# A change to a kernel

A Trainium2 kernel in raw Bass. Each change is traced through the code before it is run; then its result is given, and at the end why.

## The inputs

From the reference program:

~~~python
kernel_name = 'mk_flamingo_gated_d2_seqx_r8_682f0c'
~~~

The reference program's inputs, by name, type and shape:

~~~text
x: float32 [8, 128, 256]
ctx_2048: float32 [8, 128, 256]
g_xattn: float32 [2]
g_ffn: float32 [2]
L0_ffn_base_W: float32 [256, 256]
L0_ffn_router_W: float32 [32, 256]
L0_ffn_A: float32 [64, 256]
L0_ffn_B: float32 [256, 64]
L0_ffn_biases: float32 [64]
L1_xattn_ssm_kernel: float32 [16, 256]
L1_xattn_D: float32 [16]
L1_ffn_W1: float32 [8, 256, 512]
L1_ffn_b1: float32 [8, 512]
L1_ffn_W2: float32 [8, 512, 512]
L1_ffn_b2: float32 [8, 512]
L1_ffn_W3: float32 [8, 512, 256]
L1_ffn_b3: float32 [8, 256]
L1_ffn_Wg: float32 [256, 8]
L1_ffn_bg: float32 [8]
~~~

## The kernel

This version passes the check below. Parts that the changes do not touch are left out, as marked.

~~~python
from contextlib import ExitStack
import concourse.bass as bass
from concourse import mybir
F32 = mybir.dt.float32
F32R = mybir.dt.float32r
BF16 = mybir.dt.bfloat16
I32 = mybir.dt.int32
U32 = mybir.dt.uint32
ALU = mybir.AluOpType
ACT = mybir.ActivationFunctionType
AX = mybir.AxisListType
P = 128
EPS = 1e-5
MASKED = -1e30
TAKEN = -3e38
def flamingo_two_layers(nc, x, ctx_2048, ctx_t, ctx_t_rev, g_xattn, g_ffn, lora_w, lora_bt, lora_biases,
                        ssm_kernel, ssm_d, w1, w2, w3, b1, b2, b3, wg, bg, head_halves, out):
    NB, S, DM = x.shape
    assert S == P and DM == 2 * P
    NH, HD = 16, DM // 16
    G = 4
    NG = NH // G
    NR = lora_biases.shape[0]
    NRT = NR // 2
    TOP = 8
    CH = ssm_d.shape[0]
    CD = P // CH
    L = DM
    NE, _, HF = w1.shape
    KF = HF // P
    NT = (2 * NB * S - NE) // P + NE
    SCALING = 2
    OH = 32
    sorted_x = nc.dram_tensor("sorted_x", [NT * P, DM], F32, kind="Internal").ap()
    sorted_y = nc.dram_tensor("sorted_y", [NT * P, DM], F32, kind="Internal").ap()
    kernels = nc.dram_tensor("kernels", [CH, P - 1 + L], F32, kind="Internal").ap()
    with ExitStack() as ctx:
        def sb(name, shape, dt=F32):
            return ctx.enter_context(nc.sbuf_tensor(name, shape, dt))
        def sem(name):
            return ctx.enter_context(nc.semaphore(name))
        X = sb("X", [P, NB, DM])
        HN = sb("HN", [P, NB, DM])
# ... lines 44 to 50 left out
        anti = sb("anti", [P, P])
        causal = sb("causal", [P, G, P], BF16)
        before = sb("before", [P, P], BF16)
        ones = sb("ones", [P, P], BF16)
        halves = sb("halves", [P, 2])
        gates = sb("gates", [P, 4])
# ... lines 57 to 104 left out
        HT = sb("HT", [P, NB, 2, P])
        with ExitStack() as room:
            def sa(name, shape, dt=F32):
                return room.enter_context(nc.sbuf_tensor(name, shape, dt))
            C = sa("C", [P, NB, DM])
# ... lines 110 to 121 left out
        with ExitStack() as room:
            def sl(name, shape, dt=F32):
                return room.enter_context(nc.sbuf_tensor(name, shape, dt))
            LW = sl("LW", [P, 2, NRT + NR + DM])
            LB = sl("LB", [NR, DM])
# ... lines 127 to 135 left out
        with ExitStack() as room:
            def sc_(name, shape, dt=F32):
                return room.enter_context(nc.sbuf_tensor(name, shape, dt))
            kp = sc_("kp", [CH, P - 1 + L])
            dcol = sc_("dcol", [CH, 1])
            CT = sc_("CT", [P, 2, NB, P])
            QT = sc_("QT", [P, 2, NB, P])
            us = [sc_(f"us{p}", [P, L]) for p in range(2)]
            kv = [sc_(f"kv{p}", [P, 2, NB, CD * CD]) for p in range(2)]
            z = [sc_(f"z{p}", [P, NB, CD * CD]) for p in range(4)]
            YO = sc_("YO", [P, 2, NB, P])
        xg = [sb(f"xg{p}", [P, DM]) for p in range(2)]
        xh = [sb(f"xh{p}", [P, 2, P], F32R) for p in range(2)]
        xl = [sb(f"xl{p}", [P, 2, P], F32R) for p in range(2)]
        a1 = [sb(f"a1{p}", [P, HF]) for p in range(2)]
        a2 = [sb(f"a2{p}", [P, HF]) for p in range(2)]
        h1h = sb("h1h", [P, KF, P], F32R)
        h1l = sb("h1l", [P, KF, P], F32R)
        h2h = sb("h2h", [P, KF, P], F32R)
        h2l = sb("h2l", [P, KF, P], F32R)
        yt = [sb(f"yt{p}", [P, DM]) for p in range(2)]
        gy = [sb(f"gy{p}", [P, 2, DM]) for p in range(2)]
        bank = [ctx.enter_context(nc.psum_tensor(f"bank{i}", [P, 512], F32)) for i in range(8)]
        loaded_x = sem("loaded_x")
        loaded_c = sem("loaded_c")
        loaded_ct = [sem("loaded_ct0"), sem("loaded_ct1")]
        loaded_small = sem("loaded_small")
        loaded_lora = sem("loaded_lora")
        loaded_ctx_rev = sem("loaded_ctx_rev")
        loaded_bias = sem("loaded_bias")
        loaded_b2 = sem("loaded_b2")
        loaded_u = [sem("loaded_u0"), sem("loaded_u1")]
        loaded_w = [sem("loaded_w1"), sem("loaded_w2"), sem("loaded_w3")]
        cleared = sem("cleared")
        consts = sem("consts")
        pool_step = sem("pool_step")
        dve_step = sem("dve_step")
        tanh_done = sem("tanh_done")
        var_done = sem("var_done")
        rstd_done = sem("rstd_done")
        xn_done = sem("xn_done")
        q_turned = sem("q_turned")
        qh_done = sem("qh_done")
        va_done = sem("va_done")
        scores_done = sem("scores_done")
        max_done = sem("max_done")
        shifted = sem("shifted")
        out_step = sem("out_step")
        probs_done = sem("probs_done")
        p_turned = sem("p_turned")
        pt_done = sem("pt_done")
        pv_done = sem("pv_done")
        os_done = sem("os_done")
        o_turned = sem("o_turned")
        attn_done = sem("attn_done")
        stats_done = sem("stats_done")
        normed = sem("normed")
        h_turned = sem("h_turned")
        ht_done = sem("ht_done")
        routed = sem("routed")
        sig_done = sem("sig_done")
        gated = sem("gated")
        g_turned = sem("g_turned")
        mgt_done = sem("mgt_done")
        ffn_done = sem("ffn_done")
        x2_done = sem("x2_done")
        kv_done = sem("kv_done")
        conv_done = sem("conv_done")
        z_done = sem("z_done")
        yo_done = sem("yo_done")
        y_turned = sem("y_turned")
        x3_done = sem("x3_done")
        logits_done = sem("logits_done")
        gexp_done = sem("gexp_done")
        gshift_done = sem("gshift_done")
        chosen_done = sem("chosen_done")
        counted = sem("counted")
        slots_done = sem("slots_done")
        plan_done = sem("plan_done")
        scattered = sem("scattered")
        loaded_xg = [sem("loaded_xg0"), sem("loaded_xg1")]
        x_turned = sem("x_turned")
        xh_done = sem("xh_done")
        xl_done = sem("xl_done")
        l1_done = sem("l1_done")
        l2_done = sem("l2_done")
        l3_done = sem("l3_done")
        a1_done = sem("a1_done")
        a2_done = sem("a2_done")
        g1_done = sem("g1_done")
        g2_done = sem("g2_done")
        h1_turned = sem("h1_turned")
        h2_turned = sem("h2_turned")
        h1h_done = sem("h1h_done")
        h1l_done = sem("h1l_done")
        h2h_done = sem("h2h_done")
        h2l_done = sem("h2l_done")
        y_done = sem("y_done")
        stored_y = [sem("stored_y0"), sem("stored_y1")]
        kernel_row = sem("kernel_row")
        kernels_stored = sem("kernels_stored")
        split_w = [sem("split_w1"), sem("split_w2"), sem("split_w3")]
        gathered = [sem("gathered0"), sem("gathered1")]
        final_done = sem("final_done")
        stored_out = [sem("stored_out0"), sem("stored_out1")]
        CREDIT = 8
        by_dve = (xn_done, shifted, attn_done, z_done, a1_done, a2_done, xl_done, h1l_done, h2l_done, y_done, final_done)
        by_act = (os_done, qh_done, probs_done, pt_done, g1_done, g2_done, xh_done, h1h_done, h2h_done)
        by_pe = (o_turned, q_turned, scores_done, p_turned, pv_done, conv_done, l1_done, l2_done, l3_done, x_turned,
                 h1_turned, h2_turned)
        by_pool = (va_done, kv_done)
        ringed = {s.name for s in by_dve + by_act + by_pe + by_pool}
        def of(s, n):
            assert s.name in ringed
            return n + CREDIT
        def give_credit(eng, sems):
            for s in sems:
                eng.sem_inc(s, CREDIT)
        GROUPS = NB * NG
        def run_groups(eng, step):
            for t in range(-NG, NG):
                step(t, t % (2 * NG), t // NG)
            with eng.Fori(0, (NB - 2) // 2) as i:
                for q in range(NG, 3 * NG):
                    step(i * 2 * NG + q, q % (2 * NG), i * 2 + q // NG)
            for t in range(GROUPS - NG, GROUPS + NG + 1):
                step(t, t % (2 * NG), t // NG)
        def within(t, n):
            return not isinstance(t, int) or 0 <= t < n
        FULL = 1
        PAIRS = (NT - 4) // 2
        def run_steps(eng, step):
            for t in range(-4, FULL):
                step(t, t % 2, t // 2)
            with eng.Fori(0, PAIRS) as i:
                for q in range(FULL, FULL + 2):
                    step(i * 2 + q, q % 2, i + q // 2)
            for t in range(FULL + 2 * PAIRS, NT + 1):
                step(t, t % 2, t // 2)
        def exists(t):
            return not isinstance(t, int) or 0 <= t < NT
        block = ctx.enter_context(nc.Block())
        def to_all(ap, n):
            return bass.AP(ap.tensor, ap.offset, [[0, P], [1, n]])
        N_SMALL = 7
        N_CLEAR = -(-NT * DM // 2048)
        @block.sync
        def _(sp):
            sp.dma_start(X[:, :, :], x.rearrange("b p d -> p b d")).then_inc(loaded_x, 16)
            sp.dma_start(halves[:, :], head_halves).then_inc(loaded_small, 16)
            sp.dma_start(gates[:, 0:2], to_all(g_xattn, 2)).then_inc(loaded_small, 16)
            sp.dma_start(gates[:, 2:4], to_all(g_ffn, 2)).then_inc(loaded_small, 16)
            sp.dma_start(C[:, :, :], ctx_2048.rearrange("b p d -> p b d")).then_inc(loaded_c, 16)
            sp.dma_start(lbias[:, :], to_all(lora_biases, NR)).then_inc(loaded_small, 16)
            sp.dma_start(bgb[:, :], to_all(bg, NE)).then_inc(loaded_small, 16)
            sp.dma_start(wg_sb[:, :, :], wg.rearrange("(c p) n -> p c n", p=P)).then_inc(loaded_small, 16)
            sp.dma_start(LB[:, :], lora_bt).then_inc(loaded_small, 16)
            with sp.Fori(0, NB // 2) as i:
                for p in range(2):
                    sp.wait_ge(scores_done, of(scores_done, i * 2 * NG + (p * NG - NG)))
                    src = ctx_t[bass.ds(2 * i + p, 1), :, :].rearrange("o (c p) s -> p (o c) s", p=P)
                    sp.dma_start(ct[p][:, :, :], src).then_inc(loaded_ct[p], 16)
            sp.dma_start(LW[:, :, :], lora_w.rearrange("(c p) n -> p c n", p=P)).then_inc(loaded_lora, 16)
            for b in range(NB):
                sp.dma_start(CT[:, :, b, :], ctx_t_rev[b].rearrange("(c p) s -> p c s", p=P)).then_inc(loaded_ctx_rev, 16)
            sp.wait_ge(consts, 1)
            sp.dma_start(kp[:, P - 1:P - 1 + L], ssm_kernel).then_inc(kernel_row, 16)
            sp.dma_start(dcol[:, :], ssm_d.rearrange("(h o) -> h o", o=1)).then_inc(kernel_row, 16)
            rows = sorted_x.rearrange("(t p) d -> p t d", p=P)
            for t in range(0, NT, 2048 // DM):
                n = min(2048 // DM, NT - t)
                sp.dma_start(rows[:, t:t + n, :], zeros[:, 0:n * DM].rearrange("p (t d) -> p t d", d=DM)).then_inc(cleared, 16)
            sp.dma_start(B1[:, :], to_all(b1, NE * HF)).then_inc(loaded_bias, 16)
            sp.dma_start(B3[:, :], to_all(b3, NE * DM)).then_inc(loaded_bias, 16)
            sp.wait_ge(kernel_row, 33)
            sp.dma_start(kernels, kp[:, :]).then_inc(kernels_stored, 16)
            sp.wait_ge(kernels_stored, 16)
            with sp.Fori(0, CH // 2) as i:
                for p in range(2):
                    sp.wait_ge(conv_done, of(conv_done, i * 4 + (2 * p - 2)))
                    src = bass.AP(kernels.tensor, (2 * i + p) * (P - 1 + L), [[1, P], [1, L]])
                    sp.dma_start(us[p][:, :], src).then_inc(loaded_u[p], 16)
            sp.wait_ge(scattered, 16 * 2 * NB)
            def step(t, par, half):
                if exists(t + 4):
                    sp.wait_ge(x_turned, of(x_turned, t + 3))
                    sp.dma_start(xg[par][:, :], sorted_x[bass.ts(t + 4, P), :]).then_inc(loaded_xg[par], 16)
                if exists(t - 1):
                    sp.wait_ge(y_done, of(y_done, t))
                    sp.dma_start(sorted_y[bass.ts(t - 1, P), :], yt[1 - par][:, :]).then_inc(stored_y[1 - par], 16)
            run_steps(sp, step)
            for b in range(NB):
                sp.wait_ge(final_done, of(final_done, b + 1))
                sp.dma_start(out[b], X[:, b, :]).then_inc(stored_out[b % 2], 16)
            for p in range(2):
                sp.wait_ge(stored_out[p], 16 * NB // 2)
        @block.gpsimd
        def _(pool):
            give_credit(pool, by_pool)
            n_after = [0]
            def after(ins):
                n_after[0] += 1
                ins.then_inc(pool_step, 1)
                pool.wait_ge(pool_step, n_after[0])
            pool.memset(kp[:, :], 0.0)
            pool.memset(zeros[:, :], 0.0).then_inc(consts, 1)
            pool.memset(minus_half[:, :], -0.5)
            pool.memset(onesr[:, :], 1.0)
            pool.memset(ident[:, :], 0.0)
            pool.memset(identb[:, :], 0.0)
            pool.memset(causal[:, :, :], 0.0)
            pool.memset(ones[:, :], 1.0)
            for p in range(2):
                pool.memset(va[p][:, :, HD:OH], 0.0)
            after(pool.memset(before[:, :], 1.0))
            for p in range(2):
                pool.memset(va[p][:, :, HD:HD + 1], 1.0)
            pool.affine_select(out=ident[:, :], in_=ident[:, :], compare_op=ALU.not_equal, fill=1.0, base=0,
                               pattern=[[-1, P]], channel_multiplier=1)
            pool.affine_select(out=identb[:, :], in_=identb[:, :], compare_op=ALU.not_equal, fill=1.0, base=0,
                               pattern=[[-1, P]], channel_multiplier=1)
            pool.affine_select(out=causal[:, :, :], in_=causal[:, :, :], compare_op=ALU.is_ge, fill=MASKED, base=0,
                               pattern=[[0, G], [-1, P]], channel_multiplier=1)
            pool.affine_select(out=before[:, :], in_=before[:, :], compare_op=ALU.is_gt, fill=0.0, base=0,
                               pattern=[[1, P]], channel_multiplier=-1)
            pool.iota(iota8[:, :], pattern=[[1, NE]], base=0, channel_multiplier=0)
            pool.iota(iota_rows[:, :], pattern=[[P, NE]], base=0, channel_multiplier=0)
            pool.iota(iotat[:, :], pattern=[[1, 32]], base=-3, channel_multiplier=0).then_inc(consts, 1)
            for raw, w, loaded in ((raw1, w1, loaded_w[0]), (raw2, w2, loaded_w[1]), (raw3, w3, loaded_w[2])):
                pool.dma_start(raw[:, :, :], w[0].rearrange("(c p) n -> p c n", p=P)).then_inc(loaded, 16)
            norms = [0]
            def inverse_deviation():
                for half in range(2):
                    norms[0] += 1
                    tiles = slice(half * NB // 2, (half + 1) * NB // 2)
                    pool.wait_ge(var_done, norms[0])
                    pool.tensor_tensor(rstd[:, tiles], ve[:, tiles], minus_half[:, tiles], ALU.pow).then_inc(rstd_done, 1)
            inverse_deviation()
            parts = ((raw1, s1h, s1l, loaded_w[0], split_w[0]), (raw2, s2h, s2l, loaded_w[1], split_w[1]),
                     (raw3, s3h, s3l, loaded_w[2], split_w[2]))
            def split(e, k):
                raw, high, low, loaded, done = parts[k]
                pool.wait_ge(loaded, (e + 1) * 16)
                pool.tensor_scalar(high[:, e % 2, :, :], raw[:, :, :], 1.0, 1.0, ALU.mult, ALU.mult).then_inc(done, 1)
                pool.wait_ge(done, 2 * e + 1)
                pool.tensor_tensor(low[:, e % 2, :, :], raw[:, :, :], high[:, e % 2, :, :].bitcast(F32),
                                   ALU.subtract).then_inc(done, 1)
                if e + 1 < NE:
                    pool.wait_ge(done, 2 * e + 2)
                    pool.dma_start(raw[:, :, :], (w1, w2, w3)[k][e + 1].rearrange("(c p) n -> p c n", p=P)).then_inc(loaded, 16)
            def values(i, p):
                pool.wait_ge(pv_done, of(pv_done, i * 2 * NG + (p * NG - NG)))
                pool.wait_ge(loaded_c, 16)
                src = C[:, bass.ds(2 * i + p, 1), :].rearrange("p o (h d) -> p (o h) d", d=HD)
                pool.tensor_copy(va[p][:, :, 0:HD], src).then_inc(va_done, 1)
            for p in range(2):
                values(0, p)
            for e in range(2):
                split(e, 0)
                split(e, 2)
            with pool.Fori(1, NB // 2) as i:
                for p in range(2):
                    values(i, p)
            pool.wait_ge(kernel_row, 32)
            pool.tensor_tensor(kp[:, P - 1:P], kp[:, P - 1:P], dcol[:, :], ALU.add).then_inc(kernel_row, 1)
            inverse_deviation()
            def products(i, p):
                pool.wait_ge(conv_done, of(conv_done, i * 4 + (2 * p - 2)))
                for c in range(2):
                    kk = CT[:, c, :, bass.ds((2 * i + p) * CD, CD)]
                    o = kv[p][:, c, :, :].rearrange("p b (i j) -> p b i j", j=CD)
                    shape = [P, NB, CD, CD]
                    pool.tensor_tensor(o, kk.unsqueeze(3).broadcast_to(shape), kk.unsqueeze(2).broadcast_to(shape),
                                       ALU.mult).then_inc(kv_done, 1)
            split(0, 1)
            pool.wait_ge(loaded_ctx_rev, 16 * NB)
            for p in range(2):
                products(0, p)
            split(1, 1)
            inverse_deviation()
            with pool.Fori(1, CH // 2) as i:
                for p in range(2):
                    products(i, p)
            inverse_deviation()
            pool.wait_ge(cleared, 16 * N_CLEAR)
            pool.wait_ge(slots_done, 1)
            for b in range(NB):
                for k in range(2):
                    pool.indirect_dma_start(out=sorted_x, out_offset=bass.IndirectOffsetOnAxis(ap=slot2[:, k, b:b + 1], axis=0),
                                            in_=HN[:, b, :], in_offset=None).then_inc(scattered, 16)
            pool.wait_ge(plan_done, 1)
            for e in range(2, NE):
                last = pool.value_load(tiles_to_i[0:1, e - 2:e - 1], min_val=1, max_val=NT)
                for k, passed in enumerate((l1_done, l2_done, l3_done)):
                    pool.wait_ge(passed, of(passed, last))
                    pool.tensor_tensor(pace[:, :], onesr[:, 0:1], onesr[:, 0:1], ALU.mult)
                    split(e, k)
            for p in range(2):
                pool.wait_ge(stored_y[p], 16 * ((NT + 1 - p) // 2))
            for b in range(NB):
                pool.wait_ge(final_done, of(final_done, b - 1))
                for k in range(2):
                    pool.indirect_dma_start(out=gy[b % 2][:, k, :], out_offset=None, in_=sorted_y,
                                            in_offset=bass.IndirectOffsetOnAxis(ap=slot2[:, k, b:b + 1], axis=0)
                                            ).then_inc(gathered[b % 2], 16)
        @block.tensor
        def _(pe):
            give_credit(pe, by_pe)
            TQ, TO, SB, PTB, OB = bank[0], bank[1], bank[2:4], bank[4:6], bank[6:8]
            pe.wait_ge(consts, 2)
            def step(t, n, b):
                p, r = n // NG, n % NG
                if r == 1 and within(b + 1, NB):
                    pe.wait_ge(xn_done, of(xn_done, b + 2))
                    pe.wait_ge(qh_done, of(qh_done, b * 2 + 2))
                    for c in range(2):
                        last = pe.transpose(TQ[:, c * P:(c + 1) * P], xn[1 - p][:, c * P:(c + 1) * P], ident[:, :])
                    last.then_inc(q_turned, 1)
                if within(t, GROUPS):
                    if r == 0:
                        pe.wait_ge(loaded_ct[p], 16 * (b // 2 + 1) if isinstance(b, int) else b * 8 + (16 - 8 * p))
                        pe.wait_ge(qh_done, of(qh_done, b * 2 + 2))
                    pe.wait_ge(shifted, of(shifted, t - 1))
                    o = SB[n % 2]
                    pe.matmul(o[:, :], identb[:, :], causal[:, :, :].rearrange("p g k -> p (g k)"), start=True, stop=False,
                              skip_group_check=True)
                    for j in range(G):
                        c, odd = j // 2, j % 2
                        last = pe.matmul(o[:, j * P:(j + 1) * P], qh[p][odd][32 * r:32 * r + 32, c, :],
                                         ct[p][32 * r:32 * r + 32, c, :], start=False, stop=(j == G - 1), skip_group_check=True)
                    last.then_inc(scores_done, 1)
                if within(t - 2, GROUPS):
                    pe.wait_ge(probs_done, of(probs_done, t - 1))
                    pe.wait_ge(pt_done, of(pt_done, t - 3))
                    for j in range(G):
                        last = pe.transpose(PTB[n % 2][:, j * P:(j + 1) * P], pr[n % 2][:, j, :], ident[:, :])
                    last.then_inc(p_turned, 1)
                if within(t - 3, GROUPS):
                    m = (n - 3) % (2 * NG)
                    pm, rm = m // NG, m % NG
                    if rm == 0:
                        pe.wait_ge(va_done, of(va_done, b + 1))
                        pe.wait_ge(os_done, of(os_done, b - 1))
                    pe.wait_ge(pt_done, of(pt_done, t - 2))
                    for j in range(G):
                        h = 8 * (j // 2) + 2 * rm + j % 2
                        last = pe.matmul(OB[pm][32 * j:32 * j + 32, rm * P:(rm + 1) * P], va[pm][:, h, :], pt[m % 2][:, j, :],
                                         start=True, stop=True, skip_group_check=True)
                    last.then_inc(pv_done, 1)
                if r == 3 and within(b - 1, NB):
                    pe.wait_ge(os_done, of(os_done, b))
                    pe.wait_ge(attn_done, of(attn_done, b - 1))
                    for k in range(NG):
                        last = pe.transpose(TO[:, k * P:(k + 1) * P], os_[:, k, :], ident[:, :])
                    last.then_inc(o_turned, 1)
            run_groups(pe, step)
            pairs = [0]
            def turn_norm(banks):
                first = 2 * pairs[0]
                for b in range(NB):
                    pe.wait_ge(normed, first + b + 1)
                    if b >= 4 and b % 2 == 0:
                        pe.wait_ge(ht_done, pairs[0] - 1)
                    for c in range(2):
                        last = pe.transpose(banks[(b // 2) % 2][:, (2 * (b % 2) + c) * P:(2 * (b % 2) + c + 1) * P],
                                            HN[:, b, c * P:(c + 1) * P], ident[:, :])
                    if b % 2:
                        pairs[0] += 1
                        last.then_inc(h_turned, 1)
            turn_norm(bank[0:2])
            pe.wait_ge(loaded_lora, 16)
            pe.wait_ge(loaded_small, 16 * N_SMALL)
            pe.wait_ge(attn_done, of(attn_done, NB))
            NW = NRT + NR
            for b in range(NB):
                if b % 2 == 0:
                    pe.wait_ge(ht_done, b // 2 + 1)
                for c in range(2):
                    last = pe.matmul(bank[2 + b // 4][:, (b % 4) * P:(b % 4) * P + NW], HT[:, b, c, :], LW[:, c, 0:NW],
                                     start=(c == 0), stop=(c == 1), skip_group_check=True)
                if b % 4 == 3:
                    last.then_inc(routed, 1)
            for b in range(NB):
                o = bank[4 + b // 2][:, (b % 2) * DM:(b % 2 + 1) * DM]
                for c in range(2):
                    pe.matmul(o, HT[:, b, c, :], LW[:, c, NW:NW + DM], start=(b % 2 == 0 and c == 0), stop=False,
                              skip_group_check=True)
            for b in range(NB):
                pe.wait_ge(gated, b + 1)
# ... lines 525 to 527 left out
            for b in range(NB):
                o = bank[4 + b // 2][:, (b % 2) * DM:(b % 2 + 1) * DM]
                if b % 4 == 0:
                    pe.wait_ge(mgt_done, b // 4 + 1)
                last = pe.matmul(o, mgT[:, b, :], LB[:, :], start=False, stop=True, skip_group_check=True)
                if b % 2:
                    last.then_inc(ffn_done, 1)
            YB = bank[2:6]
            def convolve(i, p):
                pe.wait_ge(loaded_u[p], i * 16 + 16)
                for c in range(2):
# ... lines 539 to 543 left out
                    if c == 0:
                        last = pe.matmul(o, us[p][:, 0:P], rhs[:, 0, :], start=True, stop=True)
                    else:
                        pe.matmul(o, us[p][:, P:2 * P], rhs[:, 0, :], start=True, stop=False)
                        last = pe.matmul(o, us[p][:, 0:P], rhs[:, 1, :], start=False, stop=True)
                    last.then_inc(conv_done, 1)
            convolve(0, 0)
            pe.wait_ge(x2_done, NB // 2)
            convolve(0, 1)
            turn_norm(bank[0:2])
            with pe.Fori(1, CH // 2) as i:
                for p in range(2):
                    convolve(i, p)
            pe.wait_ge(yo_done, 1)
            for b in range(NB):
                if b >= 4:
                    pe.wait_ge(x3_done, b - 3)
                for c in range(2):
                    last = pe.transpose(bank[b % 4][:, c * P:(c + 1) * P], YO[:, c, b, :], ident[:, :])
                last.then_inc(y_turned, 1)
            turn_norm(bank[4:6])
            for b in range(NB):
                if b % 2 == 0:
                    pe.wait_ge(ht_done, 8 + b // 2 + 1)
                for c in range(2):
                    last = pe.matmul(bank[6][:, b * NE:(b + 1) * NE], HT[:, b, c, :], wg_sb[:, c, :],
                                     start=(c == 0), stop=(c == 1), skip_group_check=True)
            last.then_inc(logits_done, 1)
            pe.wait_ge(chosen_done, 1)
            pe.matmul(bank[7][:, 0:NB * NE], before[:, :], chosen[:, :, :].rearrange("p b e -> p (b e)"), start=True,
                      stop=False, skip_group_check=True)
            for b in range(NB - 1):
                for b2 in range(b + 1, NB):
                    pe.matmul(bank[7][:, b2 * NE:(b2 + 1) * NE], ones[:, :], chosen[:, b, :],
                              start=False, stop=(b == NB - 2), skip_group_check=True)
            for b in range(NB):
                last = pe.matmul(bank[4][:, 0:NE], ones[:, :], chosen[:, b, :], start=(b == 0), stop=(b == NB - 1))
            last.then_inc(counted, 1)
            pe.wait_ge(plan_done, 1)
            def experts(t):
                v = pe.value_load(step_e[0:1, bass.ds(t + 2, 1)], min_val=0, max_val=NE ** 3 - 1)
                return {-1: v % NE, 1: (v // NE) % NE, 2: v // (NE * NE)}
            def layer(e, k, o, high, low, w_high, w_low, n_k, done):
                pe.wait_ge(split_w[k], e * 2 + 2)
                for j in range(n_k):
                    for m, (a, w) in enumerate(((high, w_high), (high, w_low), (low, w_high))):
                        last = pe.matmul(o, a[:, j, :], w[:, bass.ds(e % 2, 1), j, :].rearrange("p o n -> p (o n)"),
                                         start=(j == 0 and m == 0), stop=(j == n_k - 1 and m == 2))
                last.then_inc(done, 1)
            def turn(o, src, n_k, done):
                for j in range(n_k):
                    last = pe.transpose(o[:, j * P:(j + 1) * P], src[:, j * P:(j + 1) * P], ident[:, :])
                last.then_inc(done, 1)
            def step(t, par, half):
                e = experts(t) if not isinstance(t, int) or t >= -2 else {}
                if exists(t - 1):
                    pe.wait_ge(h2h_done, of(h2h_done, t))
                    pe.wait_ge(h2l_done, of(h2l_done, t))
                    pe.wait_ge(y_done, of(y_done, t - 1))
                    layer(e[-1], 2, bank[5][:, 0:DM], h2h, h2l, s3h, s3l, KF, l3_done)
                if exists(t + 1):
                    pe.wait_ge(g1_done, of(g1_done, t + 2))
                    pe.wait_ge(h1l_done, of(h1l_done, t + 1))
                    turn(bank[1], a1[1 - par], KF, h1_turned)
                if exists(t):
                    pe.wait_ge(g2_done, of(g2_done, t + 1))
                    pe.wait_ge(h2l_done, of(h2l_done, t))
                    turn(bank[2], a2[par], KF, h2_turned)
                if exists(t + 2):
                    pe.wait_ge(xh_done, of(xh_done, t + 3))
                    pe.wait_ge(xl_done, of(xl_done, t + 3))
                    pe.wait_ge(a1_done, of(a1_done, t + 2))
                    layer(e[2], 0, bank[3][:, :], xh[par], xl[par], s1h, s1l, 2, l1_done)
                if exists(t + 3):
                    pe.wait_ge(loaded_xg[1 - par], 16 * (half + (par + 3) // 2 + 1))
                    pe.wait_ge(xl_done, of(xl_done, t + 3))
                    turn(bank[0], xg[1 - par], 2, x_turned)
                if exists(t + 1):
                    pe.wait_ge(h1h_done, of(h1h_done, t + 2))
                    pe.wait_ge(h1l_done, of(h1l_done, t + 2))
                    pe.wait_ge(a2_done, of(a2_done, t + 1))
                    layer(e[1], 1, bank[4][:, :], h1h, h1l, s2h, s2l, KF, l2_done)
            run_steps(pe, step)
        @block.scalar
        def _(act):
            give_credit(act, by_act)
            act.wait_ge(loaded_small, 16 * N_SMALL)
            act.activation(tg[:, :], gates[:, :], ACT.Tanh).then_inc(tanh_done, 1)
            def step(t, n, b):
                p, r = n // NG, n % NG
                if within(t, GROUPS):
                    act.wait_ge(shifted, of(shifted, t + 1))
                    act.activation(pr[n % 2][:, :, :], pr[n % 2][:, :, :], ACT.Exp).then_inc(probs_done, 1)
                if r == 1 and within(b + 1, NB):
                    act.wait_ge(q_turned, of(q_turned, b + 2))
                    act.wait_ge(scores_done, of(scores_done, b * NG))
                    for odd in range(2):
                        act.activation(qh[1 - p][odd][:, :, :], bank[0][:, 0:DM].rearrange("p (c s) -> p c s", c=2), ACT.Copy,
                                       scale=halves[:, odd:odd + 1]).then_inc(qh_done, 1)
                if within(t - 2, GROUPS):
                    act.wait_ge(p_turned, of(p_turned, t - 1))
                    act.wait_ge(pv_done, of(pv_done, t - 3))
                    act.activation(pt[n % 2][:, :, :], bank[4 + n % 2][:, :].rearrange("p (g s) -> p g s", g=G),
                                   ACT.Copy).then_inc(pt_done, 1)
                if r == 2 and within(b - 1, NB):
                    act.wait_ge(pv_done, of(pv_done, b * NG))
                    act.wait_ge(o_turned, of(o_turned, b - 1))
                    act.activation(os_[:, :, :], bank[6 + (1 - p)][:, :].rearrange("p (r s) -> p r s", r=NG),
                                   ACT.Copy).then_inc(os_done, 1)
            run_groups(act, step)
            copied = [0]
            def copy_turned(banks, dst):
                for k in range(NB // 2):
                    copied[0] += 1
                    act.wait_ge(h_turned, copied[0])
                    act.activation(dst(k), banks[k % 2][:, :].rearrange("p (b c s) -> p b c s", b=2, c=2),
                                   ACT.Copy).then_inc(ht_done, 1)
            copy_turned(bank[0:2], lambda k: HT[:, 2 * k:2 * k + 2, :, :])
            for k in range(2):
                act.wait_ge(routed, k + 1)
                act.activation(sg[:, 4 * k:4 * k + 4, :], bank[2 + k][:, :].rearrange("p (b n) -> p b n", b=4)[:, :, 0:NRT],
                               ACT.Exp, scale=-1.0).then_inc(sig_done, 1)
            for k in range(2):
                act.wait_ge(g_turned, k + 1)
                act.activation(mgT[:, 4 * k:4 * k + 4, :], bank[k][0:NR, :].rearrange("p (b s) -> p b s", b=4),
                               ACT.Copy).then_inc(mgt_done, 1)
            copy_turned(bank[0:2], lambda k: QT[:, :, 2 * k:2 * k + 2, :].rearrange("p c b s -> p b c s"))
            act.wait_ge(x2_done, NB)
            act.dma_start(B2[:, :], to_all(b2, NE * HF)).then_inc(loaded_b2, 16)
            copy_turned(bank[4:6], lambda k: HT[:, 2 * k:2 * k + 2, :, :])
            act.wait_ge(gshift_done, 1)
            act.activation(gl[:, :, :], gl[:, :, :], ACT.Exp).then_inc(gexp_done, 1)
            act.activation(gelu_table[:, :], ones[:, 0:1], ACT.Gelu)
            def step(t, par, half):
                if exists(t):
                    act.wait_ge(a2_done, of(a2_done, t + 1))
                    act.activation(a2[par][:, :], a2[par][:, :], ACT.Gelu).then_inc(g2_done, 1)
                if exists(t + 1):
                    act.wait_ge(h1_turned, of(h1_turned, t + 2))
                    act.wait_ge(l2_done, of(l2_done, t + 1))
                    act.activation(h1h[:, :, :], bank[1][:, :].rearrange("p (k s) -> p k s", k=KF), ACT.Copy).then_inc(h1h_done, 1)
                if exists(t):
                    act.wait_ge(h2_turned, of(h2_turned, t + 1))
                    act.wait_ge(l3_done, of(l3_done, t))
                    act.activation(h2h[:, :, :], bank[2][:, :].rearrange("p (k s) -> p k s", k=KF), ACT.Copy).then_inc(h2h_done, 1)
                if exists(t + 2):
                    act.wait_ge(a1_done, of(a1_done, t + 3))
                    act.activation(a1[par][:, :], a1[par][:, :], ACT.Gelu).then_inc(g1_done, 1)
                if exists(t + 3):
                    act.wait_ge(x_turned, of(x_turned, t + 4))
                    act.wait_ge(l1_done, of(l1_done, t + 2))
                    act.activation(xh[1 - par][:, :, :], bank[0][:, 0:DM].rearrange("p (c s) -> p c s", c=2),
                                   ACT.Copy).then_inc(xh_done, 1)
            run_steps(act, step)
        @block.vector
        def _(dve):
            give_credit(dve, by_dve)
            n_after = [0]
            def after(ins):
                n_after[0] += 1
                ins.then_inc(dve_step, 1)
                dve.wait_ge(dve_step, n_after[0])
            norms = [0]
            halves_of_batches = [range(0, NB // 2), range(NB // 2, NB)]
            def add_up(batches):
                for b in batches:
                    ins = dve.bn_aggr(mv[:, b, :], stats[:, b, :])
                after(ins)
                some = slice(batches[0], batches[-1] + 1)
                dve.tensor_scalar(ve[:, some], mv[:, some, 1], EPS, None, ALU.add).then_inc(var_done, 1)
            def norm(batches):
                norms[0] += 1
                dve.wait_ge(rstd_done, norms[0])
                for b in batches:
                    dve.tensor_scalar(HN[:, b, :], X[:, b, :], mv[:, b, 0:1], rstd[:, b:b + 1], ALU.subtract,
                                      ALU.mult).then_inc(normed, 1)
            def update_and_norm(update, updated):
                for batches in halves_of_batches:
                    for b in batches:
                        update(b)
                    dve.wait_ge(updated, batches[-1] + 1)
                    for b in batches:
                        ins = dve.bn_stats(stats[:, b, :], X[:, b, :])
                    after(ins)
                    add_up(batches)
                for batches in halves_of_batches:
                    norm(batches)
# ... lines 731 to 738 left out
            def step(t, n, b):
                p, r = n // NG, n % NG
                if r == 0 and within(b + 1, NB):
                    dve.wait_ge(q_turned, of(q_turned, b))
                    nb = b + 1
                    dve.tensor_scalar(xn[1 - p][:, :], X[:, bass.ds(nb, 1), :].rearrange("p o d -> p (o d)"),
                                      mv[:, bass.ds(nb, 1), 0:1].rearrange("p o d -> p (o d)"), rstd[:, bass.ds(nb, 1)],
                                      ALU.subtract, ALU.mult).then_inc(xn_done, 1)
                if within(t, GROUPS):
                    dve.wait_ge(scores_done, of(scores_done, t + 1))
                    sg_ = bank[2 + n % 2][:, :].rearrange("p (g k) -> p g k", g=G)
                    dve.tensor_reduce(mx[:, n % 2, :], sg_, AX.X, ALU.max).then_inc(max_done, 1)
                    dve.wait_ge(max_done, t + 1)
                    dve.wait_ge(p_turned, of(p_turned, t - 1))
                    dve.tensor_tensor(pr[n % 2][:, :, :], sg_, mx[:, n % 2, :].unsqueeze(2).broadcast_to([P, G, P]),
                                      ALU.subtract).then_inc(shifted, 1)
                if r == 3 and within(b - 1, NB):
                    def then(k, ins):
                        ins.then_inc(out_step, 1)
                        dve.wait_ge(out_step, (b - 1) * 4 + k)
                    dve.wait_ge(o_turned, of(o_turned, b))
                    o = bank[1][:, :].rearrange("p (r g d) -> p r g d", r=NG, g=G)
                    w = rsum[:, :].rearrange("p (r g) -> p r g", g=G)
                    then(1, dve.reciprocal(w, o[:, :, :, HD]))
                    then(2, dve.tensor_scalar(rsum[:, :], rsum[:, :], tg[:, 0:1], None, ALU.mult))
                    for c in range(2):
                        ins = dve.tensor_tensor(on[:, c * P:(c + 1) * P].rearrange("p (r o d) -> p r o d", o=2, d=HD),
                                                o[:, :, 2 * c:2 * c + 2, 0:HD],
                                                w[:, :, 2 * c:2 * c + 2].unsqueeze(3).broadcast_to([P, NG, 2, HD]), ALU.mult)
                        if c == 0:
                            ins.then_inc(out_step, 1)
                    then(4, ins)
                    xb = X[:, bass.ds(b - 1, 1), :].rearrange("p o d -> p (o d)")
                    dve.tensor_tensor(xb, on[:, :], xb, ALU.add).then_inc(attn_done, 1)
                    dve.wait_ge(attn_done, of(attn_done, b))
                    dve.bn_stats(stats[:, bass.ds(b - 1, 1), :].rearrange("p o d -> p (o d)"), xb).then_inc(stats_done, 1)
# ... lines 775 to 781 left out
            for k, batches in enumerate(halves_of_batches):
                some = slice(batches[0], batches[-1] + 1)
                dve.wait_ge(sig_done, k + 1)
                after(dve.tensor_scalar(sg[:, some, :], sg[:, some, :], 1.0, None, ALU.add))
                ins = dve.reciprocal(sg[:, some, :], sg[:, some, :])
            after(ins)
# ... lines 788 to 797 left out
            after(dve.reciprocal(r8[:, :], s8[:, :]))
            dve.tensor_scalar(r8[:, :], r8[:, :], float(TOP * SCALING), None, ALU.mult)
            after(dve.scalar_tensor_tensor(out=rep[:, :, :], in0=rep[:, :, :], scalar=TAKEN, in1=sc[:, :, :],
                                           op0=ALU.is_equal, op1=ALU.mult))
# ... lines 802 to 805 left out
            def add_ffn(b):
                if b % 2 == 0:
                    dve.wait_ge(ffn_done, b // 2 + 1)
                dve.scalar_tensor_tensor(out=X[:, b, :], in0=bank[4 + b // 2][:, (b % 2) * DM:(b % 2 + 1) * DM],
                                         scalar=tg[:, 2:3], in1=X[:, b, :], op0=ALU.mult, op1=ALU.add).then_inc(x2_done, 1)
# ... lines 811 to 815 left out
            def weigh(i, n):
                p, c = n // 2, n % 2
                cols = bass.ds((2 * i + p) * CD, CD)
                dve.wait_ge(conv_done, of(conv_done, i * 4 + (n + 1)))
                dve.wait_ge(dve_step, i * 4 + (first_sum + n - 3))
                dve.tensor_tensor(z_ij[n], bank[2 + n][:, :].rearrange("p (b i j) -> p b i j", b=NB, j=CD),
                                  QT[:, c, :, cols].unsqueeze(3).broadcast_to(by_ij), ALU.mult).then_inc(z_done, 1)
            def sum_up(i, n):
                p, c = n // 2, n % 2
                cols = bass.ds((2 * i + p) * CD, CD)
                dve.wait_ge(z_done, of(z_done, i * 4 + (n + 1)))
                dve.tensor_reduce(YO[:, c, :, cols], z_ij[n].rearrange("p b i j -> p b j i"), AX.X, ALU.add).then_inc(dve_step, 1)
# ... lines 828 to 842 left out
            def add_hyena(b):
                dve.wait_ge(y_turned, b + 1)
                dve.scalar_tensor_tensor(out=X[:, b, :], in0=bank[b % 4][:, 0:DM], scalar=tg[:, 1:2], in1=X[:, b, :],
                                         op0=ALU.mult, op1=ALU.add).then_inc(x3_done, 1)
# ... lines 847 to 859 left out
            after(ins)
            dve.tensor_scalar(wtok[:, :, :], top8[:, :, 0:2], tg[:, 3:4], None, ALU.mult)
            for b in range(NB):
                ins = dve.max_index(tidx[:, b, :], top8[:, b, :], gl[:, b, :])
# ... lines 864 to 874 left out
            after(dve.tensor_reduce(tiles_of[:, :], over[:, :, :], AX.X, ALU.add))
            after(dve.tensor_scalar(tiles_of[:, :], tiles_of[:, :], 1.0, None, ALU.max))
            after(dve.tensor_tensor_scan(tiles_to[:, :], onesr[:, :], tiles_of[:, :], 0.0, ALU.mult, ALU.add))
            after(dve.tensor_tensor(first_slot[:, :], tiles_to[:, :], tiles_of[:, :], ALU.subtract))
            after(dve.tensor_scalar(first_slot[:, :], first_slot[:, :], float(P), None, ALU.mult))
            after(dve.tensor_tensor(slotf[:, :, :], bank[7][:, 0:NB * NE].rearrange("p (b e) -> p b e", e=NE),
                                    first_slot[:, :].unsqueeze(1).broadcast_to(by_e), ALU.add))
# ... lines 882 to 900 left out
            def bias_at(t, table, n):
                e = dve.value_load(et[0:1, bass.ds(t + 3, 1)], min_val=0, max_val=NE - 1)
                return table[:, bass.ds(e * n, n)]
            def low(dst, src, high_part, done):
                dve.tensor_tensor(dst, src, high_part.bitcast(F32), ALU.subtract).then_inc(done, 1)
            def step(t, par, half):
                if exists(t):
                    bias = bias_at(t, B2, HF)
                    dve.wait_ge(l2_done, of(l2_done, t + 1))
                    dve.wait_ge(h2_turned, of(h2_turned, t - 1))
                    dve.tensor_tensor(a2[par][:, :], bank[4][:, :], bias, ALU.add).then_inc(a2_done, 1)
                if exists(t - 1):
                    bias = bias_at(t - 1, B3, DM)
                    dve.wait_ge(l3_done, of(l3_done, t))
                    dve.wait_ge(stored_y[1 - par], 16 * (half + (par - 1) // 2))
                    dve.tensor_tensor(yt[1 - par][:, :], bank[5][:, 0:DM], bias, ALU.add).then_inc(y_done, 1)
                if exists(t + 1):
                    dve.wait_ge(h1h_done, of(h1h_done, t + 2))
                    dve.wait_ge(l2_done, of(l2_done, t + 1))
                    low(h1l[:, :, :], bank[1][:, :].rearrange("p (k s) -> p k s", k=KF), h1h[:, :, :], h1l_done)
                if exists(t):
                    dve.wait_ge(h2h_done, of(h2h_done, t + 1))
                    dve.wait_ge(l3_done, of(l3_done, t))
                    low(h2l[:, :, :], bank[2][:, :].rearrange("p (k s) -> p k s", k=KF), h2h[:, :, :], h2l_done)
                if exists(t + 2):
                    bias = bias_at(t + 2, B1, HF)
                    dve.wait_ge(l1_done, of(l1_done, t + 3))
                    dve.wait_ge(h1_turned, of(h1_turned, t + 1))
                    dve.tensor_tensor(a1[par][:, :], bank[3][:, :], bias, ALU.add).then_inc(a1_done, 1)
                if exists(t + 3):
                    dve.wait_ge(xh_done, of(xh_done, t + 4))
                    dve.wait_ge(l1_done, of(l1_done, t + 2))
                    low(xl[1 - par][:, :, :], bank[0][:, 0:DM].rearrange("p (c s) -> p c s", c=2), xh[1 - par][:, :, :], xl_done)
# ... lines 934 to 940 left out
def kernel(**inputs):
# ... lines 942 to 975 left out
    for name, v in arrays.items():
        v = np.ascontiguousarray(v)
        feed[f"in_{name}"] = v
        args[name] = nc.dram_tensor(f"in_{name}", v.shape, mybir.dt.from_np(v.dtype), kind="ExternalInput").ap()
    result = nc.dram_tensor("result", a["x"].shape, mybir.dt.float32, kind="ExternalOutput").ap()
# ... lines 981 to 984 left out
~~~

## The check

Each version is built for the chip and then run in the instruction-level simulator with its race detector on. The run must end, and the outputs must be finite and agree with the reference within bounds. A version can fail by a data race, a semaphore race, a deadlock, NaN or inf, wrong values, a read of memory that it has not written, or a refusal by the build. The simulator fills memory that was never written with NaN and refuses most reads of bytes that still belong to an earlier tile.

## Change 1, to the kernel above

~~~diff
--- before.py
+++ after.py
@@ -212,7 +212,7 @@
         counted = sem("counted")
         slots_done = sem("slots_done")
         plan_done = sem("plan_done")
-        scattered = sem("scattered")
+        scattered = [sem("scattered0"), sem("scattered1")]
         loaded_xg = [sem("loaded_xg0"), sem("loaded_xg1")]
         x_turned = sem("x_turned")
         xh_done = sem("xh_done")
@@ -278,6 +278,7 @@
         def to_all(ap, n):
             return bass.AP(ap.tensor, ap.offset, [[0, P], [1, n]])
         N_SMALL = 7
+        EARLY = 5
         N_CLEAR = -(-NT * DM // 2048)
         @block.sync
         def _(sp):
@@ -315,7 +316,8 @@
                     sp.wait_ge(conv_done, of(conv_done, i * 4 + (2 * p - 2)))
                     src = bass.AP(kernels.tensor, (2 * i + p) * (P - 1 + L), [[1, P], [1, L]])
                     sp.dma_start(us[p][:, :], src).then_inc(loaded_u[p], 16)
-            sp.wait_ge(scattered, 16 * 2 * NB)
+            sp.wait_ge(scattered[0], 32 * EARLY)
+            sp.wait_ge(scattered[1], 32 * (NB - EARLY))
             def step(t, par, half):
                 if exists(t + 4):
                     sp.wait_ge(x_turned, of(x_turned, t + 3))
@@ -422,7 +424,7 @@
             for b in range(NB):
                 for k in range(2):
                     pool.indirect_dma_start(out=sorted_x, out_offset=bass.IndirectOffsetOnAxis(ap=slot2[:, k, b:b + 1], axis=0),
-                                            in_=HN[:, b, :], in_offset=None).then_inc(scattered, 16)
+                                            in_=HN[:, b, :], in_offset=None).then_inc(scattered[b // EARLY], 16)
             pool.wait_ge(plan_done, 1)
             for e in range(2, NE):
                 last = pool.value_load(tiles_to_i[0:1, e - 2:e - 1], min_val=1, max_val=NT)
@@ -443,6 +445,10 @@
             give_credit(pe, by_pe)
             TQ, TO, SB, PTB, OB = bank[0], bank[1], bank[2:4], bank[4:6], bank[6:8]
             pe.wait_ge(consts, 2)
+            def warm_up(n, o):
+                for _ in range(n):
+                    pe.matmul(o[:, :], ones[:, :], causal[:, :, :].rearrange("p g k -> p (g k)"), start=True, stop=True)
+            warm_up(13, TO)
             def step(t, n, b):
                 p, r = n // NG, n % NG
                 if r == 1 and within(b + 1, NB):
@@ -623,6 +629,8 @@
                     pe.wait_ge(h1l_done, of(h1l_done, t + 2))
                     pe.wait_ge(a2_done, of(a2_done, t + 1))
                     layer(e[1], 1, bank[4][:, :], h1h, h1l, s2h, s2l, KF, l2_done)
+            pe.wait_ge(scattered[0], 32 * EARLY)
+            warm_up(20, bank[5])
             run_steps(pe, step)
         @block.scalar
         def _(act):
~~~

### Trace

1. The hunks, in order.
 - `scattered` becomes a list of two semaphores, `scattered0` and `scattered1`.
 - `EARLY = 5` is a new Python constant.
 - SP's single wait of `16 * 2 * NB` becomes two waits, `32 * EARLY` and `32 * (NB - EARLY)`.
 - Pool's sixteen scatter DMAs increment `scattered[b // EARLY]`.
 - PE gains `warm_up`, called with 13 matmuls into `TO` (bank[1]) straight after `pe.wait_ge(consts, 2)`. It reads `ones` and `causal`.
 - PE gains a wait on `scattered[0]` and 20 matmuls into bank[5] before `run_steps(pe, step)`.

2. What is NB? The FFN uses `bank[4 + b // 2]` for every b, and the attention output update `mgT[:, 4 * k:4 * k + 4, :]` for k in 0..1 covers all batches, so NB = 8. For b = 0..4, `b // 5` is 0; for b = 5, 6, 7 it is 1. The index never reaches 2. Increments: scattered[0] gets 5 · 2 · 16 = 160, and `32 * EARLY` = 160. scattered[1] gets 3 · 2 · 16 = 96, and `32 * (8 - 5)` = 96. Both waits ask for the full total.

3. Could a wait be met by a mixture of partial DMA increments? The Trainium skill on DMA warns that two transfers in flight sharing a semaphore can fill each other's count at an intermediate value. Here every wait is for the total of all increments that the semaphore ever receives, so it can be met only once each DMA has posted all 16. The PE wait on `scattered[0]` at 160 is the same total, and two engines waiting on one monotone semaphore clear nothing. No different set of increments can satisfy any of the three waits.

4. Does SP still see all of sorted_x before its first load? Its loads in `run_steps(sp, step)` follow both waits in SP's program, so the ten early and the six late scatters have landed. The zero fill is still ordered by Pool's `pool.wait_ge(cleared, 16 * N_CLEAR)` before the first scatter. No other printed line names `scattered`. Lines 934 to 940 and others are left out and cannot be checked for the old name.

5. Can the new PE wait form a cycle? Before the scatters, Pool waits on `cleared` (SP, queued before its wait on `kernel_row`), on `slots_done` (DVE, after `counted`), and before that runs `products` under `conv_done` and `inverse_deviation`. PE has issued the convolutions, the last `turn_norm`, the logits and `counted` before it reaches the new wait. It has also passed `pe.wait_ge(plan_done, 1)`. `slots_done` is incremented on hidden DVE lines, but DVE's expert steps come after the plan, and Pool's scatters precede its own `plan_done` wait and its waits on l1_done, l2_done and l3_done. Nothing between `counted` and the scatters needs a PE expert step, so the 160 arrives and PE continues. SP, ACT and DVE merely wait on PE's first transposes in the meantime; SP's first xg loads need `of(x_turned, -1)` = 7 for t = -4, and the credit of 8 covers that.

6. Are the first warm-up's operands written? `pool.memset(ones[:, :], 1.0)` precedes `after(pool.memset(before...))`. `causal` is cleared before that same `after`, and its affine_select comes before `pool.iota(iotat...).then_inc(consts, 1)`. PE waits for consts = 2, which needs both the zeros memset and that iota.

7. Is the causal select finished when iota's increment is seen? Formerly the first read of `causal` also followed `xn_done` and `qh_done`; the read has moved earlier. On Pool, each core works on its own 16 partitions in instruction order, and completion of an instruction needs all eight cores. The iota writes all 128 partitions, so every core has gone through its share of the earlier affine_select. Can the detector credit that same-engine order? SP already relies on the same form: `pool.memset(kp[:, :], 0.0)` carries no increment, the following zeros memset carries it, and after `sp.wait_ge(consts, 1)` SP overwrites a part of kp by DMA. The old path to causal via `rstd_done` was likewise an increment of a later Pool instruction. The read is ordered.

8. Legality of the matmul. Stationary `ones` is [128, 128] BF16; moving `causal` is [128, 4, 128] BF16, contiguous, flattened to 512 columns; output is [128, 512] F32, 2048 bytes, exactly one bank. Both operands start at partition 0. `start=True, stop=True` opens and closes each group. Operand dtypes agree.

9. Values: each output is a column sum of at most 127 entries of -1e30, about -1.27e32, within fp32 range. Neither inf nor NaN arises. The result is never read if later writers cover what readers take; this is followed in steps 10 and 12.

10. Bank[1] after the first warm-up. At t = -4..0, the only printed bank[1] access is the `TO[:, k * P:(k + 1) * P]` transposes at r = 3 with b - 1 >= 0, so b = 1. They cover k = 0..3, all 512 columns, before `o_turned`. DVE reads `bank[1]` only after `dve.wait_ge(o_turned, of(o_turned, b))`. At b = 1 that is 9, credit 8 plus the first real increment. Credits alone do not open it. PE writes land in issue order as the PSUM notes of the Trainium skill state, so the transposes overwrite the warm-up values. ACT's early work is tanh in SBUF and `qh` from bank[0]; there is no bank conflict.

11. Bank[5] before the second warm-up. Who read it last? ACT's `copy_turned(bank[4:6], ...)` reads bank[5] for k = 1 and 3. PE waits `ht_done, 8 + b // 2 + 1` for b = 0, 2, 4, 6, that is up to 12, which is all three sets of four copies. So ACT's final read of bank[5] is complete before the logits, hence before the warm-up. DVE's earlier reads there, `weigh` with n = 3 and `add_ffn`, precede `yo_done` and `x2_done`, both awaited by PE. The count matmuls use bank[4] and the ranks bank[7], so DVE planning reads do not meet bank[5]. Lines 882 to 900 are partly hidden, though nothing printed puts data in bank[5] for them.

12. Bank[5] after the warm-up: the first expert use is `layer(e[-1], 2, bank[5][:, 0:DM], ...)` at t = 1, with start=True on its first matmul. That clears the bank's has_written bits and overwrites columns 0..255. DVE reads only `bank[5][:, 0:DM]`, after `l3_done` at 9. Columns 256..511 hold warm-up values, unread. Neither accumulation nor a concurrent read touches them.

13. Are `ones` and `causal` still intact for the late warm-up? `before`, `ones` and `causal` are allocated with `sb` on the outer stack, not inside a `room`, so the later xg, a1 and h1h tensors cannot share their bytes. ACT also reads `ones` near there for its Gelu table; for this SBUF tensor, PE's read beside ACT's read is harmless. `causal` has no printed writer after set-up.

14. Names and order: `warm_up` is defined in PE's function before both calls, and its parameter `o` shadows nothing needed. `EARLY` is defined before the engine blocks. One extra semaphore on roughly a hundred stays within the 256 on the core, of which some are reserved. The has_written bits in bank[1] and bank[5] are handled by the transposes and by start=True.

15. Weighing: no fault was found. The riskiest new access is the early PE read of `causal`, closed by `pool.iota(iotat...).then_inc(consts, 1)` with `pe.wait_ge(consts, 2)`. The next is bank[5], closed by the `ht_done` wait reaching 12. Remaining doubt lies with unseen lines naming `scattered`. The forecast is a pass.

Verdict before the run: it passes the check (chance of passing: 93 in 100).

### Result

The version passed the check.

## Why change 1 passed

A near version failed with a semaphore race:

~~~text
SemaphoreRace: PE (I-1432) waits for semaphore $160 scattered >= 160, which can be met by Pool (I-420) (incremented it to 16), Pool (I-423) (incremented it to 32), Pool (I-426) (incremented it to 48), Pool (I-429) (incremented it to 64), Pool (I-432) (incremented it to 80), Pool (I-435) (incremented it to 96), Pool (I-438) (incremented it to 112), Pool (I-441) (incremented it to 128), Pool (I-444) (incremented it to 144), Pool (I-447) (incremented it to 160) and also by Pool (I-438) (incremented it to 112), Pool (I-441) (incremented it to 128), Pool (I-444) (incremented it to 144), Pool (I-447) (incremented it to 160), Pool (I-450) (incremented it to 176), Pool (I-453) (incremented it to 192 [cut]
~~~

From that version to this one:

~~~diff
--- before.py
+++ after.py
@@ -213,5 +213,5 @@
         slots_done = sem("slots_done")
         plan_done = sem("plan_done")
-        scattered = sem("scattered")
+        scattered = [sem("scattered0"), sem("scattered1")]
         loaded_xg = [sem("loaded_xg0"), sem("loaded_xg1")]
         x_turned = sem("x_turned")
@@ -279,4 +279,5 @@
             return bass.AP(ap.tensor, ap.offset, [[0, P], [1, n]])
         N_SMALL = 7
+        EARLY = 5
         N_CLEAR = -(-NT * DM // 2048)
         @block.sync
@@ -316,5 +317,6 @@
                     src = bass.AP(kernels.tensor, (2 * i + p) * (P - 1 + L), [[1, P], [1, L]])
                     sp.dma_start(us[p][:, :], src).then_inc(loaded_u[p], 16)
-            sp.wait_ge(scattered, 16 * 2 * NB)
+            sp.wait_ge(scattered[0], 32 * EARLY)
+            sp.wait_ge(scattered[1], 32 * (NB - EARLY))
             def step(t, par, half):
                 if exists(t + 4):
@@ -423,5 +425,5 @@
                 for k in range(2):
                     pool.indirect_dma_start(out=sorted_x, out_offset=bass.IndirectOffsetOnAxis(ap=slot2[:, k, b:b + 1], axis=0),
-                                            in_=HN[:, b, :], in_offset=None).then_inc(scattered, 16)
+                                            in_=HN[:, b, :], in_offset=None).then_inc(scattered[b // EARLY], 16)
             pool.wait_ge(plan_done, 1)
             for e in range(2, NE):
@@ -628,5 +630,5 @@
                     pe.wait_ge(a2_done, of(a2_done, t + 1))
                     layer(e[1], 1, bank[4][:, :], h1h, h1l, s2h, s2l, KF, l2_done)
-            pe.wait_ge(scattered, 16 * (2 * NB - 6))
+            pe.wait_ge(scattered[0], 32 * EARLY)
             warm_up(20, bank[5])
             run_steps(pe, step)
~~~

The easiest place to break was the new PE wait ahead of `warm_up(20, bank[5])`. The near version had PE wait for `16 * (2 * NB - 6)` = 160 on the one `scattered`, which all 16 scatter DMAs raise, to 256. The message says this wait can be met by the increments of I-420 to I-447, and also by a set holding later ones such as I-450 and I-453.

The rule is in both the message and the Trainium skill's DMA page: DMAs in flight together that share a semaphore can finish in pieces, so an intermediate count does not say which have landed.

In this version `scattered[b // EARLY]` sends b = 0..4 (10 DMAs) to the first semaphore, total 160, and b = 5..7 (6 DMAs) to the second, total 96. PE's `pe.wait_ge(scattered[0], 32 * EARLY)` still asks for 160, but that is now everything the semaphore ever receives. SP asks for both full totals, so sorted_x is complete before its loads. The warm-up results stay harmless: the b = 1 transposes rewrite bank[1] before `o_turned` rises above its credit, and the first `layer(...)` into bank[5] starts with `start=True`, with only columns 0 to 255 read.

On a chip. No chip run of this version is shown, and a pass in the simulator leaves that open.

The trace in hindsight. The forecast was right. Steps 2 and 3 decided it, by finding that 160 and 96 are full totals. Two slips change nothing. Step 2 calls `mgT` part of "the attention output update"; it feeds the FFN matmuls that end in `ffn_done`. Step 10 says "At t = -4..0, the only printed bank[1] access is" the r = 3 transposes for b = 1; with NG = 4 these come at t = 7, and none falls in -4..0. Step 7 takes that "The iota writes all 128 partitions", but the allocation of `iotat` is left out. Steps 4, 5 and 11 lean partly on left-out vector lines. The pass settles, for the simulator, the early read of `causal`, the reuse of bank[5], and the fear of a leftover use of the old name.

To carry over. When a second engine is made to wait for some of a group of DMAs that can be in flight together, check that its threshold equals the full total of every increment to that semaphore that is ordered neither after the wait nor after the increments it counts; a subset can be given its own semaphore, and here SP, which needs the whole group, then waits on both.
